# A change to a kernel

A Trainium2 kernel in raw Bass. Each change is traced through the code before it is run; then its result is given, and at the end why.

## The inputs

From the reference program:

~~~python
kernel_name = 'mk_gnn_preln_d2_gnn_r64_388e84'
~~~

The reference program's inputs, by name, type and shape:

~~~text
x: float32 [50000, 256]
src: int32 [12500]
dst: int32 [12500]
edge_attr_64: float32 [12500, 64]
edge_weight: float32 [12500]
L0_gnn_ln_g: float32 [256]
L0_gnn_ln_b: float32 [256]
L0_gnn_Wq: float32 [256, 256]
L0_gnn_bq: float32 [256]
L0_gnn_Wk: float32 [256, 256]
L0_gnn_bk: float32 [256]
L0_gnn_Wv: float32 [256, 256]
L0_gnn_bv: float32 [256]
L0_gnn_Wo: float32 [256, 256]
L0_gnn_bo: float32 [256]
L0_gnn_Wdk: float32 [256, 64]
L0_gnn_bdk: float32 [256]
L0_gnn_Wdv: float32 [256, 64]
L0_gnn_bdv: float32 [256]
L1_gnn_W: float32 [256, 256]
L1_gnn_b: float32 [256]
L1_gnn_W1: float32 [256, 256]
L1_gnn_b1: float32 [256]
L1_gnn_W2: float32 [256, 256]
L1_gnn_b2: float32 [256]
~~~

## The kernel

This version passes the check below. Parts that the changes do not touch are left out, as marked.

~~~python
from contextlib import ExitStack
import concourse.bass as bass
import numpy as np
from concourse import mybir
P = 128
D = 256
R = 64
N = 50000
E = 12500
KC = D // P
EC = -(-E // P)
ET = E - (EC - 1) * P
G = 4
GN = G * P
NG = -(-N // GN)
GT = (N - (NG - 1) * GN) // G
COLS = NG * G
ROWS = NG * GN
assert ROWS - N >= P
MESSAGE_STEPS = 7
PAIR_STEPS = 5
NODE_STEPS = 11
EP = EC // 2
AHEAD = 5
HOT_FIRST, HOT_LOOPS = 48, 80
HOT_STEP = 6
LOADS_AT = 72
CUTOFF = 5.0
EPS = 1e-5
PI = 3.14159265358979
# ... lines 31 to 34 left out
ALU = mybir.AluOpType
ACT = mybir.ActivationFunctionType
class Step:
    def __init__(self, off, reg=None, unroll=1):
        self.off, self.reg, self.unroll = off, reg, unroll
    def back(self, n):
        return Step(self.off - n, self.reg, self.unroll)
    def within(self, count):
        return self.reg is not None or 0 <= self.off < count
    def past(self, n):
        return self.reg is not None or self.off >= n
    def value(self, add=0, times=1):
        if self.reg is None:
            return (self.off + add) * times
        return self.reg * (self.unroll * times) + (self.off + add) * times
    def slot(self, ring):
        return self.off % ring
    def pair(self):
        return self.off // 2 % 2
    def turns(self, ring, times=16, add=1):
        if self.reg is None:
            return times * (self.off // ring + add)
        return self.reg * (times * (self.unroll // ring)) + times * (self.off // ring + add)
def run_steps(eng, count, depth, unroll, warm, body, start=0, head=None):
    first = -(-(depth + warm) // unroll)
    last = (count - 1) // unroll
    for s in range(start, first * unroll):
        body(Step(s))
    if head is not None:
        eng.addr_align(256, offset=head, max_nops=0)
    with eng.Fori(first, last) as reg:
        for u in range(unroll):
            body(Step(u, reg, unroll))
    for s in range(last * unroll, count + depth):
        body(Step(s))
def build(nc, x, ends, dst, src, edge_attr, edge_weight, columns, qkv_t, qkv_b, wo_in, wd_in, w_in, w1_in, w2_in,
          bo, b2, out):
    ctx = ExitStack()
    with ctx:
        def sb(name, shape, dt=F32):
            return ctx.enter_context(nc.sbuf_tensor(name, shape, dt))
        def ring(name, n, shape, dt=F32):
            return [sb(f"{name}{i}", shape, dt) for i in range(n)]
        def sem(name):
            return ctx.enter_context(nc.semaphore(name))
        def sems(name, n):
            return [sem(f"{name}_{i}") for i in range(n)]
        sums0 = nc.dram_tensor("sums0_dram", (ROWS + P, D), F32).ap()
        sums1 = nc.dram_tensor("sums1_dram", (ROWS + P, D), F32).ap()
        keys = nc.dram_tensor("keys_dram", (EC * P,), F32).ap()
        bank = ctx.enter_context(nc.psum_tensor("bank", [P, 8, 512], F32))
        identity = sb("identity", [P, P])
        before = sb("before", [P, 2 * P])
# ... lines 88 to 90 left out
        half_pi = sb("half_pi", [P, 1])
# ... lines 92 to 110 left out
        def temp(shape, dt=F32):
            return place(early, shape, dt)
        wq_t = temp([P, KC, 3 * D])
        qkv_w = sb("qkv_w", [P, KC, 3 * D])
        wo_t = sb("wo_t", [P, KC, D])
        w_t = temp([P, KC, D])
# ... lines 117 to 122 left out
        b01_col = sb("b01_col", [P, KC])
        rows = temp([1, 3 * D])
        first_row = temp([P, P])
        e_dst = temp([EC, P], I32)
        src_f = sb("src_f", [P, EC])
        dst_f = sb("dst_f", [P, EC])
        ew_f = sb("ew_f", [P, EC])
        node_i = sb("node_i", [P, EC, 2], I32)
        e_key = temp([EC, P], I32)
        e_keyf = temp([EC, P])
        key_i = temp([P, EC, 2], I32)
        key_j = temp([P, EC, 2], I32)
        pkey = temp([P, EC])
        ckey = sb("ckey", [P, EC, 2])
        part_f = sb("part_f", [P, 1])
        valid = sb("valid", [P, EC])
        edge_no = temp([P, EC], I32)
        away = temp([P, EC])
        turns_i = temp([P, EC], I32)
        cut = sb("cut", [P, EC])
        off_d = sb("off_d", [P, EC])
        off_s = sb("off_s", [P, EC])
        norm = sb("norm", [P, EC])
        dump_f = sb("dump_f", [P, 2])
        dump_i = sb("dump_i", [P, 2], I32)
        iota_c = sb("iota_c", [P, COLS], F16)
        iota_p = temp([P, P], F16)
        iota_i = temp([P, COLS], I32)
        deg1 = temp([P, COLS])
        root = temp([P, COLS])
        turn = temp([P, COLS])
        some = temp([P, COLS])
        dinv = sb("dinv", [P, COLS])
        dinv2 = sb("dinv2", [P, COLS])
        hot_p = [temp([P, P]) for _ in range(4)]
        hot_c = [temp([P, COLS]) for _ in range(4)]
        s_ldw, s_rows, s_ends, s_ew, s_qkv = sem("s_ldw"), sem("s_rows"), sem("s_ends"), sem("s_ew"), sem("s_qkv")
        s_const, s_dve, s_pre_pe = sem("s_const"), sem("s_dve"), sem("s_pre_pe")
        s_fill, s_fill1, s_key, s_keys = sem("s_fill"), sem("s_fill1"), sem("s_key"), sem("s_keys")
        s_hot, s_hotmm, s_pass = sem("s_hot"), sem("s_hotmm"), sem("s_pass")
        s_fillrow, s_tab_sb, s_cos, s_zero = sem("s_fillrow"), sem("s_tab_sb"), sem("s_cos"), sem("s_zero")
        s_deg, s_rsq = sem("s_deg"), sem("s_rsq")
        s_turned, s_ready = sem("s_turned"), sem("s_ready")
        CG = ring("cg_", 3, [P, G, 2 * D])
        fill_b, fill_0 = CG[0][:, 0:2, :], CG[0][:, 2:4, :]
        rows_b = fill_b.rearrange("p a d -> p (a d)")
        rows_0 = fill_0.rearrange("p a d -> p (a d)")
        XS = [CG[1][:, i // 2, i % 2 * D:(i % 2 + 1) * D] for i in range(4)]
        G2 = [CG[2][:, i, :].rearrange("p (a d) -> p a d", a=2) for i in range(4)]
# ... lines 172 to 177 left out
        VE = ring("ve_", 2, [P, 4, 2, 1])
        RS = ring("rs_", 2, [P, 3, 2, 1])
        nbz = ring("nbz_", 2, [P, 2, 2])
        zT = ring("zT_", 2, [P, 2 * KC, P])
        DS = ring("ds_", 2, [P, 2 * D])
        KD = ring("kd_", 2, [P, D])
# ... lines 184 to 188 left out
        EQ = [ring(f"eq{i}_", 2, [P, (i + 1) * P]) for i in range(2)]
        MSG = ring("msg_", 2, [P, D])
        ST = ring("stt_", 2, [P, 2, KC, P])
        UB4 = sb("ub4", [P, 4, D])
        UB = [UB4[:, i, :] for i in range(4)]
# ... lines 194 to 198 left out
        (m_st1, m_mv1, m_nm1, m_ve1, m_h, m_st2, m_mv2, m_ve, m_rs, m_nb, m_z, m_keep, m_T, m_zT, m_D, m_kv, m_q,
         m_ds, m_kd, m_at, m_sa, m_aa, m_eq, m_cnt, m_fst, m_idx, m_msg, m_S, m_ST, m_U, m_UB) = [
            sem("m_" + n) for n in ("st1 mv1 nm1 ve1 h st2 mv2 ve rs nb z keep T zT D kv q ds kd at sa aa eq cnt fst "
                                    "idx msg S ST U UB").split()]
        m_sc = sem("m_sc")
        def halved(t, i):
            return t[:, 2 * i:2 * i + 2, :].rearrange("p a d -> p (a d)").rearrange("p (a d) -> p a d", a=4)
# ... lines 206 to 214 left out
        EN = ring("en_", 2, [P, 2, 2 * P])
        sidx2 = ring("sidx2_", 4, [P, 2], I32)
        row_k = ring("row_k_", 2, [P, 2 * P])
        HT = ring("ht_", 2, [P, 2 * P])
# ... lines 219 to 222 left out
        fst2 = ring("fst2_", 4, [P, 2])
        n_row, n_key, n_c0, n_sc = sems("n_row", 2), sems("n_key", 2), sems("n_c0", 2), sem("n_sc")
        (n_x1, n_st, n_mv, n_ve, n_rs, n_nb, n_h, n_eq, n_cnt, n_en, n_fst, n_idx, n_U, n_UB, n_ht, n_look,
         n_sel, n_norm) = [sem("n_" + n) for n in "x1 st mv ve rs nb h eq cnt en fst idx U UB ht look sel norm".split()]
        def part(width):
            return place(late, [P, width])
        X = [part(G * D) for _ in range(4)]
        X1 = [part(G * D) for _ in range(8)]
        H = [part(G * D) for _ in range(2)]
        H1 = [part(G * D) for _ in range(2)]
        AG = [part(G * D) for _ in range(2)]
# ... lines 234 to 236 left out
        OUT = rooms[0:2]
# ... lines 238 to 242 left out
        (g_st, g_mv, g_ve, g_rs, g_rsd, g_nb, g_h, g_xh, g_h1, g_ag, g_T, g_hT, g_m1, g_rT, g_m2, g_fin) = [
            sem("g_" + n) for n in "st mv ve rs rsd nb h xh h1 ag T hT m1 rT m2 fin".split()]
        s_end2 = sem("s_end2")
        b2_rows = sb("b2_rows", [P, G * D])
        s_b2, g_bits, g_seed = sem("s_b2"), sem("g_bits"), sem("g_seed")
        def pass_on(eng, *waits):
            for s, v in waits:
                eng.wait_ge(s, v)
            if not all(isinstance(v, int) for _, v in waits):
                eng.sem_inc(s_pass)
        def group(t, k, parts=P):
            return t[bass.ds(k.value(0, GN), parts * G), :].rearrange("(p j) d -> p (j d)", j=G)
        def parts_of(k):
            return GT if k.reg is None and k.off == NG - 1 else P
        def last_pairs(messages2, nodes):
            for i in range(AHEAD):
                nodes(Step(i))
                if EP + 1 + i < EP + PAIR_STEPS:
                    messages2(Step(EP + 1 + i))
        block = ctx.enter_context(nc.Block())
        @block.sync
        def _(sp):
            sp.dma_start(rows_b, bo.rearrange("(a d) -> a d", a=1).broadcast_to([P, G * D])).then_inc(s_fillrow, 16)
            sp.dma_start(node_i[:, :, :], ends).then_inc(s_ends, 16)
            sp.dma_start(ew_f[:, :], edge_weight).then_inc(s_ew, 16)
            sp.dma_start(e_dst[:, :], dst.rearrange("(c p) -> c p", p=P)).then_inc(s_rows, 16)
            LATER = 4
            def load_edges(s):
                k = s
                q = k.slot(2)
                if k.within(EP):
                    if k.past(2):
                        pass_on(sp, (m_D, k.value(-1, 2)))
                    sp.dma_start(aT[q][0:R, :], edge_attr[:, bass.ds(k.value(0, 2 * P), 2 * P)]
                                 ).then_inc(m_attr[q], 16)
                    if k.past(2):
                        pass_on(sp, (m_eq, k.value(-1)))
                    sp.dma_start(row_d[q][:, :],
                                 dst[bass.ds(k.value(0, 2 * P), 2 * P)].rearrange("(a e) -> a e", a=1)
                                 .broadcast_to([P, 2 * P])).then_inc(m_row[q], 16)
                k = s.back(LATER)
                if k.within(EP):
                    for i in range(2):
                        sp.dma_start(sums1[bass.ds(k.value(0, 2 * GN) + i * GN, GN), :]
                                     .rearrange("(p j) d -> p (j d)", j=G), rows_0).then_inc(s_fill1, 16)
            assert NG == EC == 2 * EP
            for k in range(2):
                load_edges(Step(k))
            sp.wait_ge(s_fillrow, 16)
            for i in range(NG):
                if i in (LOADS_AT, LOADS_AT + 12):
                    load_edges(Step(2 + (i - LOADS_AT) // 12))
                sp.dma_start(group(sums0, Step(i)), rows_b).then_inc(s_fill, 16)
            sp.dma_start(sums0[ROWS:ROWS + P, :], rows_b[:, 0:D]).then_inc(s_fill, 16)
            sp.wait_ge(s_key, 1)
            sp.dma_start(keys.rearrange("(c p) -> c p", p=P), e_keyf[:, :]).then_inc(s_keys, 16)
            sp.wait_ge(s_zero, 1)
            sp.dma_start(sums1[ROWS:ROWS + P, :], rows_0[:, 0:D]).then_inc(s_fill1, 16)
            run_steps(sp, EP, LATER, 2, 2, load_edges, start=LATER)
            def load_src(s):
                k = s
                if k.within(EP):
# ... lines 305 to 308 left out
                    sp.dma_start(row_k[k.slot(2)][:, :],
                                 keys[bass.ds(k.value(0, 2 * P), 2 * P)].rearrange("(a e) -> a e", a=1)
                                 .broadcast_to([P, 2 * P])).then_inc(n_key[k.slot(2)], 16)
                    if k.past(2):
                        pass_on(sp, (n_eq, k.value(-1)))
                    sp.dma_start(row_s[k.slot(2)][:, :],
                                 src[bass.ds(k.value(0, 2 * P), 2 * P)].rearrange("(a e) -> a e", a=1)
                                 .broadcast_to([P, 2 * P])).then_inc(n_row[k.slot(2)], 16)
            run_steps(sp, EP, 0, 4, 4, load_src)
            sp.wait_ge(s_end2, 1)
            STORE = NODE_STEPS + 1
# ... lines 320 to 343 left out
        def _(pool):
            c = [0]
            def link(ins):
                c[0] += 1
                ins.then_inc(s_const, 1)
                pool.wait_ge(s_const, c[0])
            link(pool.iota(iota_i[:, :], [[1, COLS]], base=0, channel_multiplier=0))
            link(pool.memset(ones[:, :], 1.0))
            link(pool.affine_select(out=identity[:, :], in_=ones[:, :], compare_op=ALU.is_equal, fill=0.0,
                                    base=0, pattern=[[-1, P]], channel_multiplier=1))
            link(pool.memset(minus_half[:, :], -0.5))
            link(pool.iota(edge_no[:, :], [[P, EC]], base=0, channel_multiplier=1))
            link(pool.iota(dump_i[:, :], [[ROWS - N, 2]], base=N, channel_multiplier=1))
            link(pool.memset(before[:, 0:P], 1.0))
            link(pool.affine_select(out=lower, in_=ones[:, :], compare_op=ALU.is_gt, fill=0.0,
                                    base=0, pattern=[[-1, P]], channel_multiplier=1))
            last_node = pool.to_reg(N - 1)
            last_row = pool.to_reg(ROWS + P - 1)
            def inv_sqrt(var, to, ready, done, k):
                width = var.shape[1]
                pool.wait_ge(ready, k.value(1))
                pool.tensor_tensor(to, var, minus_half[:, 0:width].rearrange("p (a b) -> p a b", b=1),
                                   ALU.pow).then_inc(done, 1)
            def scatter_add(sums, idx, rows, done):
                pool.indirect_dma_start(sums, bass.IndirectOffsetOnAxis(idx, 0), rows, None,
                                        bounds_check=last_row, compute_op=ALU.add).then_inc(done, 16)
            def gather(to, table, idx, bound, done):
                pool.indirect_dma_start(to, None, table, bass.IndirectOffsetOnAxis(idx, 0), bounds_check=bound,
                                        oob_is_err=True).then_inc(done, 16)
            def gather_x(p):
                if p >= 2:
                    pool.wait_ge(m_h, p - 1)
                for k in (2 * p, 2 * p + 1):
                    gather(XS[k % 4], x, node_i[:, k, 1:2], last_node, m_x[p % 2])
                    gather(kept[:, k, :], x, node_i[:, k, 0:1], last_node, m_x[p % 2])
            def messages(p):
                if p < EP:
                    gather_x(p)
                k = p - 7
                if 0 <= k < EP:
                    pool.wait_ge(m_UB, k + 1)
                    pool.wait_ge(m_idx, k + 1)
                    if k >= 1:
                        pool.wait_ge(m_sc, 32 * k)
                    else:
                        pool.wait_ge(s_fill, 16 * (NG + 1))
                    for i in range(2):
                        scatter_add(sums0, sidx[:, 2 * k + i:2 * k + i + 1], UB[2 * (k % 2) + i], m_sc)
                k = p - 2
                if 0 <= k < EP:
                    if k >= 2:
                        pool.wait_ge(m_keep, k - 1)
                        pool.wait_ge(m_z, 2 * k - 2)
                    pool.wait_ge(m_ve, k + 1)
                    pool.tensor_tensor(RS[k % 2][:, :, :, :].rearrange("p a b c -> p (a b) c"),
                                       VE[k % 2][:, 1:4, :, :].rearrange("p a b c -> p (a b) c"),
                                       minus_half[:, 0:6].rearrange("p (a b) -> p a b", b=1), ALU.pow).then_inc(m_rs, 1)
            pool.wait_ge(s_ends, 16)
            for p in range(EP + MESSAGE_STEPS):
                messages(p)
            pool.wait_ge(m_sc, 16 * EC)
            def messages2(s):
                p = s.off
                if p < EP:
                    if p >= 2:
                        pool.wait_ge(n_x1, p - 1)
                    for i in range(2):
                        gather(C0[p % 2][:, i, :], sums0, node_i[:, 2 * p + i, 0:1], last_row, n_c0[p % 2])
                k = p - 1
                if 0 <= k < EP:
                    inv_sqrt(ve[k % 2][:, :, :], rs[k % 2][:, :, :], n_ve, n_rs, s.back(1))
                k = p - 5
                if 0 <= k < EP:
                    pool.wait_ge(n_UB, k + 1)
                    pool.wait_ge(n_idx, k + 1)
                    if k >= 1:
                        pool.wait_ge(n_sc, 32 * k)
                    else:
                        pool.wait_ge(s_fill1, 16 * (NG + 1))
                    for i in range(2):
                        scatter_add(sums1, sidx2[k % 4][:, i:i + 1], UB[2 * (k % 2) + i], n_sc)
            for p in range(EP + 1):
                messages2(Step(p))
            def nodes(s):
                k = s.back(2)
# ... lines 429 to 437 left out
                if k.within(NG + 4):
                    if k.reg is None and k.off > NG + 1:
                        pool.wait_ge(g_h1, k.value(-5))
                    inv_sqrt(b_ve[k.slot(2)][:, :, :], b_rs[k.slot(2)][:, :, :], g_ve, g_rs, k)
# ... lines 442 to 444 left out
        def _(dve):
            c = [0]
            def link(ins):
                c[0] += 1
                ins.then_inc(s_dve, 1)
                dve.wait_ge(s_dve, c[0])
            link(dve.memset(half_pi[:, :], PI / 2))
            dve.wait_ge(s_const, 1)
            link(dve.tensor_copy(iota_c[:, :], iota_i[:, :]))
            link(dve.tensor_copy(iota_p[:, :], iota_i[:, 0:P]))
            dve.wait_ge(s_ends, 16)
            link(dve.tensor_scalar(key_j[:, :, 1], node_i[:, :, 1], 2, P - 1, ALU.logical_shift_right,
                                   ALU.bitwise_and))
            link(dve.tensor_copy(pkey[:, :], key_j[:, :, 1]))
            link(dve.tensor_scalar(key_i[:, :, :], node_i[:, :, :], 9, 2, ALU.logical_shift_right,
                                   ALU.logical_shift_left))
            link(dve.tensor_scalar(key_j[:, :, :], node_i[:, :, :], G - 1, None, ALU.bitwise_and))
            link(dve.tensor_tensor(ckey[:, :, :], key_i[:, :, :], key_j[:, :, :], ALU.add))
            dve.wait_ge(s_ew, 16)
            def col(t, k, *i):
                return t[(slice(None), bass.ds(k.value(0), 1), *i)]
            def hot(k):
                q = k.slot(4)
                if k.past(4):
                    dve.wait_ge(s_hotmm, k.value(-3))
                dve.tensor_scalar(hot_p[q][:, :], iota_p[:, :], col(pkey, k), col(ew_f, k), ALU.is_equal, ALU.mult)
                dve.tensor_scalar(hot_c[q][:, :], iota_c[:, :], col(ckey, k, 1), None, ALU.is_equal).then_inc(s_hot, 1)
            def cosine():
                link(dve.tensor_scalar(away[:, :], ew_f[:, :], -1.0, None, ALU.mult))
                link(dve.tensor_tensor(away[:, :], away[:, :], ew_f[:, :], ALU.max))
                link(dve.tensor_scalar(cut[:, :], away[:, :], PI / CUTOFF, None, ALU.mult))
                link(dve.tensor_scalar(turns_i[:, :], cut[:, :], 0.5 / PI, None, ALU.mult))
                link(dve.tensor_copy(away[:, :], turns_i[:, :]))
                link(dve.scalar_tensor_tensor(cut[:, :], away[:, :], -2 * PI, cut[:, :], ALU.mult, ALU.add))
                link(dve.tensor_scalar(away[:, :], cut[:, :], -1.0, None, ALU.mult))
                link(dve.tensor_tensor(cut[:, :], cut[:, :], away[:, :], ALU.max))
                link(dve.tensor_scalar(away[:, :], cut[:, :], -1.0, 2 * PI, ALU.mult, ALU.add))
                link(dve.tensor_tensor(cut[:, :], cut[:, :], away[:, :], ALU.min))
                dve.tensor_scalar(cut[:, :], cut[:, :], 0.0, PI, ALU.max, ALU.min).then_inc(s_cos, 1)
            def edges():
                dve.wait_ge(s_const, 8)
                link(dve.tensor_copy(dump_f[:, :], dump_i[:, :]))
                link(dve.tensor_scalar(part_f[:, :], dump_f[:, 0:1], float(-N), None, ALU.add))
                link(dve.tensor_copy(dst_f[:, :], node_i[:, :, 0]))
                link(dve.tensor_copy(src_f[:, :], node_i[:, :, 1]))
                link(dve.tensor_scalar(valid[:, :], edge_no[:, :], float(E), None, ALU.is_lt))
                for t, ends_f in ((off_d, dst_f), (off_s, src_f)):
                    for i in range(2):
                        link(dve.tensor_scalar(t[:, :].rearrange("p (c a) -> p c a", a=2)[:, :, i],
                                               ends_f[:, :].rearrange("p (c a) -> p c a", a=2)[:, :, i],
                                               dump_f[:, i:i + 1], None, ALU.subtract))
                    link(dve.tensor_tensor(t[:, :], t[:, :], valid[:, :], ALU.mult))
                dve.wait_ge(s_rows, 16)
                link(dve.tensor_scalar(e_key[:, :], e_dst[:, :], 2, P - 1, ALU.logical_shift_right, ALU.bitwise_and))
                dve.tensor_copy(e_keyf[:, :], e_key[:, :]).then_inc(s_key, 1)
                dve.wait_ge(s_cos, 2)
                link(dve.tensor_scalar(cut[:, :], cut[:, :], 0.5, 0.5, ALU.mult, ALU.add))
                link(dve.tensor_scalar(away[:, :], ew_f[:, :], CUTOFF, None, ALU.is_lt))
                link(dve.tensor_tensor(cut[:, :], cut[:, :], away[:, :], ALU.mult))
                link(dve.tensor_tensor(cut[:, :], cut[:, :], valid[:, :], ALU.mult))
            def weights():
                dve.wait_ge(s_pre_pe, 1)
                for i, w in enumerate((0, 512)):
                    wide = min(512, 3 * D - w)
                    for c in range(KC):
                        link(dve.tensor_tensor(qkv_w[:, c, w:w + wide], qkv_w[:, c, w:w + wide], bank[:, i, 0:wide],
                                               ALU.subtract))
                link(dve.tensor_tensor(qkv_w[0:1, 0, 0:2 * D], rows[:, 0:2 * D], bank[0:1, 4, :], ALU.add))
                link(dve.tensor_tensor(qkv_w[0:1, 0, 2 * D:3 * D], rows[:, 2 * D:3 * D], bank[0:1, 5, 0:D], ALU.add))
                dve.wait_ge(s_pre_pe, 2)
                link(dve.tensor_copy(w01[:, :, :].rearrange("p k d -> p (k d)"), bank[:, 3, :]))
                dve.tensor_tensor(b01_col[:, :], b1_col, bank[:, 2, 0:KC], ALU.add).then_inc(s_ready, 1)
            def degrees():
                dve.wait_ge(s_hotmm, EC)
                link(dve.tensor_scalar(deg1[:, :], bank[:, 6, 0:COLS], 1.0, None, ALU.add))
                link(dve.tensor_scalar(some[:, :], deg1[:, :], 0.0, None, ALU.is_gt))
                dve.tensor_scalar(deg1[:, :], deg1[:, :], 1e-30, None, ALU.max).then_inc(s_deg, 1)
            def inverse_roots():
                dve.wait_ge(s_rsq, 1)
                link(dve.reciprocal(root[:, :], root[:, :]))
                link(dve.tensor_tensor(turn[:, :], root[:, :], root[:, :], ALU.mult))
                link(dve.tensor_tensor(turn[:, :], turn[:, :], deg1[:, :], ALU.mult))
                link(dve.tensor_scalar(turn[:, :], turn[:, :], -0.5, 1.5, ALU.mult, ALU.add))
                link(dve.tensor_tensor(root[:, :], root[:, :], turn[:, :], ALU.mult))
                link(dve.tensor_tensor(dinv[:, :], root[:, :], some[:, :], ALU.mult))
                dve.tensor_tensor(dinv2[:, :], dinv[:, :], dinv[:, :], ALU.mult).then_inc(s_tab_sb, 1)
            for k in range(4):
                hot(Step(k))
            link(dve.memset(first_row[:, :], 0.0))
            link(dve.memset(first_row[0:1, :], 1.0))
            cosine()
            with dve.Fori(1, HOT_FIRST // 4) as reg:
                for u in range(4):
                    hot(Step(u, reg, 4))
            for i in range(2):
                link(dve.memset(aT[i][R:R + 1, :], 1.0))
                link(dve.memset(Z2[i][:, :, 0:1], 1.0))
            edges()
            weights()
            dve.memset(fill_0, 0.0).then_inc(s_zero, 1)
            with dve.Fori(HOT_FIRST // 4, HOT_LOOPS // 4) as reg:
                for u in range(4):
                    hot(Step(u, reg, 4))
            def pair_of(t, k, *i):
                return t[(slice(None), bass.ds(k.value(0, 2), 2), *i)]
            def messages(s):
                a, g, z, m = s.back(1), s.back(2), s.back(3), s.back(4)
                if a.within(EP):
                    q = a.slot(2)
                    dve.wait_ge(m_x[q], a.turns(2, 64))
# ... lines 555 to 560 left out
                def key(i):
                    q = m.slot(2)
                    dve.wait_ge(m_kv, m.value(0, 2) + i + 1)
                    dve.wait_ge(m_ds, m.value(0, 2) + i + 1)
                    dve.tensor_tensor(KD[i][:, :], bank[:, 2 + i, 0:D], DS[i][:, 0:D], ALU.mult).then_inc(m_kd, 1)
                def attend(i):
                    dve.wait_ge(m_q, m.value(0, 2) + i + 1)
                    dve.wait_ge(m_kd, m.value(0, 2) + i + 1)
                    dve.tensor_tensor_reduce(junk[i][:, :], bank[:, 4 + 3 * i, 0:D], KD[i][:, :], 1.0, 0.0,
                                             ALU.mult, ALU.add, at[m.slot(2)][:, i:i + 1]).then_inc(m_at, 1)
# ... lines 571 to 603 left out
                if m.within(EP):
# ... lines 605 to 608 left out
                    for i in range(2):
                        ins = dve.tensor_scalar(EQ[i][q][:, :], row_d[q][:, 0:(i + 1) * P],
                                                dst_f[:, bass.ds(m.value(0, 2) + i, 1)], None, ALU.is_equal)
                    ins.then_inc(m_eq, 1)
                if g.within(EP):
# ... lines 614 to 634 left out
                if m.within(EP):
                    attend(1)
                    q = m.slot(2)
                    dve.wait_ge(m_cnt, m.value(1))
                    dve.scalar_tensor_tensor(fst[q][:, :], cnt[q][:, :], 0.5, pair_of(off_d, m), ALU.is_lt,
                                             ALU.mult).then_inc(m_fst, 1)
                if g.within(EP):
# ... lines 642 to 646 left out
                if m.within(EP):
                    q = m.slot(2)
                    dve.wait_ge(m_fst, m.value(1))
                    dve.tensor_tensor(pair_of(sidx, m), fst[q][:, :], dump_f[:, :], ALU.add).then_inc(m_idx, 1)
                    dve.wait_ge(m_sa, m.value(1))
                    dve.tensor_tensor(aa[q][:, :], sa[q][:, :], pair_of(cut, m), ALU.mult).then_inc(m_aa, 1)
                    dve.wait_ge(m_aa, m.value(1))
                    if m.past(1):
                        dve.wait_ge(m_S, m.value(0))
                    for i in range(2):
                        dve.scalar_tensor_tensor(MSG[i][:, :], bank[:, 2 + i, D:2 * D], aa[q][:, i:i + 1],
                                                 DS[i][:, D:2 * D], ALU.mult, ALU.mult).then_inc(m_msg, 1)
                if s.reg is None and 1 <= s.off <= 3:
                    at0 = HOT_LOOPS + HOT_STEP * (s.off - 1)
                    for k in range(at0, min(at0 + HOT_STEP, EC)):
                        hot(Step(k))
                if s.reg is None and s.off == 3:
                    degrees()
                if s.reg is None and s.off == 5:
                    inverse_roots()
            run_steps(dve, EP, MESSAGE_STEPS, 2, 2, messages)
            dve.wait_ge(m_keep, EP)
            def cols(t, k, *i):
                return t[(slice(None), bass.ds(k.value(0, 2), 2), *i)]
            dve.wait_ge(s_fill, 16 * (NG + 1))
            dve.wait_ge(s_fill1, 16 * (NG + 1))
            def messages2(s):
                v = s.back(2)
# ... lines 675 to 681 left out
                if k.within(EP):
                    dve.wait_ge(n_key[q], k.turns(2))
                    if k.past(2):
                        dve.wait_ge(n_look, k.value(-1))
                    dve.tensor_scalar(HT[q][:, :], row_k[q][:, :], part_f[:, 0:1], None, ALU.is_equal).then_inc(n_ht, 1)
                a = s.back(1)
                q = a.slot(2)
                if a.within(EP):
# ... lines 690 to 701 left out
                    for i in range(2):
                        ins = dve.tensor_scalar(EQ2[q][:, i, :], row_s[q][:, :],
                                                src_f[:, bass.ds(a.value(0, 2) + i, 1)], None, ALU.is_equal)
                    ins.then_inc(n_eq, 1)
                    dve.wait_ge(n_x1, a.value(1))
# ... lines 707 to 709 left out
                    dve.wait_ge(n_sel, a.value(1))
                    dve.tensor_tensor(cols(norm, a), cols(found, a), cols(ew_f, a), ALU.mult).then_inc(n_norm, 1)
                    dve.wait_ge(n_eq, a.value(1))
                    dve.tensor_tensor_reduce(junk_e[0][:, 0:P], EQ2[q][:, 0, 0:P], lower, 1.0, 0.0, ALU.mult, ALU.add,
# ... lines 714 to 744 left out
            def nodes(s):
# ... lines 746 to 781 left out
                if k.within(NG):
# ... lines 783 to 786 left out
                    for j in range(G):
                        at0 = slice(j * D, (j + 1) * D)
                        ins = dve.scalar_tensor_tensor(AG[k.slot(2)][:, at0], S1[k.slot(4)][:, at0],
                                                       dinv[:, bass.ds(k.value(0, G) + j, 1)],
                                                       H1[k.slot(2)][:, at0], ALU.mult, ALU.add)
                    ins.then_inc(g_ag, 1)
            last_pairs(messages2, nodes)
            run_steps(dve, NG, NODE_STEPS, 8, 4, nodes, start=AHEAD, head=0)
        @block.scalar
        def _(act):
            act.dma_start(vectors[:, :, :], columns).then_inc(s_qkv, 16)
            act.dma_start(wq_t[:, :, :], qkv_t.rearrange("(c p) k -> p c k", p=P)).then_inc(s_qkv, 16)
            act.dma_start(rows[:, :], qkv_b.rearrange("(a d) -> a d", a=1)).then_inc(s_ldw, 16)
            act.dma_start(wd_t[:, :], wd_in).then_inc(s_ldw, 16)
            for t, w in ((w_t, w_in), (w1_raw, w1_in), (wo_t, wo_in), (w2_sb, w2_in)):
                act.dma_start(t[:, :, :], w.rearrange("(c p) k -> p c k", p=P)).then_inc(s_ldw, 16)
            act.dma_start(b2_rows[:, :], b2.rearrange("(a d) -> a d", a=1).broadcast_to([P, G * D])).then_inc(s_b2, 16)
            act.wait_ge(s_cos, 1)
            act.wait_ge(s_dve, 1)
            act.activation(cut[:, :], cut[:, :], ACT.Sin, bias=half_pi[:, 0:1], scale=-1.0).then_inc(s_cos, 1)
            act.wait_ge(s_qkv, 32)
            for k in range(KC):
                ins = act.activation(qkv_w[:, k, :], wq_t[:, k, :], ACT.Copy, scale=g_col[:, k:k + 1])
            ins.then_inc(s_turned, 1)
            def messages(s):
                if s.reg is None and s.off == 4:
                    act.wait_ge(s_deg, 1)
                    act.activation(root[:, :], deg1[:, :], ACT.Sqrt).then_inc(s_rsq, 1)
                def turned(i):
                    k = s.back(4)
                    act.wait_ge(m_T, k.value(0, 2) + i + 1)
                    if k.past(1):
                        act.wait_ge(m_q, k.value(-1, 2) + i + 1)
                    act.activation(zT[i][:, :, :].rearrange("p a e -> p (a e)"), bank[:, 0, :],
                                   ACT.Copy).then_inc(m_zT, 1)
# ... lines 822 to 830 left out
                def silu_d(i):
                    k = s.back(4)
                    act.wait_ge(m_D, k.value(0, 2) + i + 1)
                    if k.past(1):
                        act.wait_ge(m_msg, k.value(-1, 2) + i + 1)
                    act.activation(DS[i][:, :], bank[:, 1, :], ACT.Silu).then_inc(m_ds, 1)
                if s.back(4).within(EP):
                    silu_d(0)
                def scaled(i):
                    k = s.back(3)
                    q = k.slot(2)
                    act.wait_ge(m_nb, k.value(1))
                    if k.past(1):
                        act.wait_ge(m_T, k.value(-1, 2) + i + 1)
                    for e in range(2):
                        ins = act.activation(Z2[i][:, e, 1:D], G2[2 * q + i][:, e, 1:D], ACT.Identity,
                                             bias=nbz[q][:, e, i:i + 1], scale=RS[q][:, 1 + e, i, :])
                    ins.then_inc(m_z, 1)
                if s.back(4).within(EP):
# ... lines 850 to 881 left out
            def messages2(s):
                k = s.back(4)
                q = k.slot(2)
                if k.within(EP):
                    act.wait_ge(n_U, k.value(1))
                    if k.past(2):
                        act.wait_ge(n_sc, k.value(-1, 32))
                    act.activation(UB4[:, 2 * q:2 * q + 2, :].rearrange("p a d -> p (a d)"), bank[:, q, :],
                                   ACT.Copy).then_inc(n_UB, 1)
                k = s.back(2)
                q = k.slot(2)
                if k.within(EP):
                    act.wait_ge(n_nb, k.value(1))
                    if k.past(2):
                        act.wait_ge(n_U, k.value(-1))
                    for i in range(2):
                        ins = act.activation(H1e[q][:, i, :], X1e[q][:, i, :], ACT.Relu, bias=nb[q][:, i, :],
                                             scale=rs[q][:, i, :])
                    ins.then_inc(n_h, 1)
            run_steps(act, EP, 1, 4, PAIR_STEPS + 3, messages2)
            def nodes(s):
# ... lines 903 to 910 left out
                if k.within(NG):
# ... lines 912 to 914 left out
                    for j in range(G):
                        ins = act.activation(H1[k.slot(2)][:, j * D:(j + 1) * D], X1[k.slot(8)][:, j * D:(j + 1) * D],
                                             ACT.Relu, bias=b_nb[k.back(-4).slot(2)][:, G + j, :],
                                             scale=b_rs[k.back(-4).slot(2)][:, G + j, :])
                    ins.then_inc(g_h1, 1)
                k = s.back(1)
                if k.within(NG):
# ... lines 922 to 924 left out
                    for j in range(G):
                        ins = act.activation(H[k.slot(2)][:, j * D:(j + 1) * D], X[k.slot(4)][:, j * D:(j + 1) * D],
                                             ACT.Relu, bias=b_nb[k.slot(2)][:, j, :], scale=b_rs[k.slot(2)][:, j, :])
                    ins.then_inc(g_h, 1)
                k = s.back(8)
                if k.within(NG):
# ... lines 931 to 933 left out
                    for c in range(KC):
                        ins = act.activation(rT[k.slot(2)][:, c * GN:(c + 1) * GN], bank[:, 2 + c, :], ACT.Relu,
                                             bias=b01_col[:, c:c + 1])
                    ins.then_inc(g_rT, 1)
                if k.within(NG):
# ... lines 939 to 949 left out
        def _(pe):
            def hot(k):
                q = k.slot(4)
                pe.wait_ge(s_hot, k.value(1))
                first, last = k.reg is None and k.off == 0, k.reg is None and k.off == EC - 1
                pe.matmul(bank[:, 6, 0:COLS], hot_p[q][:, :], hot_c[q][:, :], start=first, stop=last).then_inc(s_hotmm, 1)
            for k in range(4):
                hot(Step(k))
            with pe.Fori(1, HOT_FIRST // 4) as reg:
                for u in range(4):
                    hot(Step(u, reg, 4))
            pe.wait_ge(s_ldw, 96)
            pe.wait_ge(s_turned, 1)
            for i in range(3):
                for k in range(KC):
                    ins = pe.matmul(bank[0:3, 4 + i // 2, (i % 2) * D:(i % 2 + 1) * D],
                                    b_col[:, k:k + 1].broadcast_to([P, 3]), wq_t[:, k, i * D:(i + 1) * D],
                                    start=(k == 0), stop=(k == KC - 1))
            for i, w in enumerate((0, 512)):
                wide = min(512, 3 * D - w)
                ins = pe.matmul(bank[:, i, 0:wide], first_row[:, :], qkv_w[:, 0, w:w + wide], start=True, stop=True)
            ins.then_inc(s_pre_pe, 1)
            for m in range(KC):
# ... lines 973 to 979 left out
            ins.then_inc(s_pre_pe, 1)
            with pe.Fori(HOT_FIRST // 4, HOT_LOOPS // 4) as reg:
                for u in range(4):
                    hot(Step(u, reg, 4))
            for k in range(HOT_LOOPS, EC):
                hot(Step(k))
            pe.wait_ge(s_const, 8)
            def messages(s):
                m = s.back(4)
# ... lines 989 to 991 left out
                def turn(k, i):
                    pe.wait_ge(m_z, k.value(0, 2) + i + 1)
                    if i or k.past(1):
                        pe.wait_ge(m_zT, k.value(0, 2) + i)
                    for e in range(2):
                        for c in range(KC):
                            ins = pe.transpose(bank[:, 0, (e * KC + c) * P:(e * KC + c + 1) * P],
                                               Z2[i][:, e, c * P:(c + 1) * P], identity[:, :])
                    ins.then_inc(m_T, 1)
                def project(i):
                    k = m
                    if i == 0 and not k.past(1):
                        pe.wait_ge(s_ready, 1)
                    if i == 0:
# ... lines 1006 to 1055 left out
            def messages2(s):
                k = s
                q = k.slot(2)
                if k.within(EP):
                    if not k.past(1):
                        for done, n in ((m_msg, EC), (m_at, EC), (m_ST, EP)):
                            pe.wait_ge(done, n)
                    pe.wait_ge(n_ht, k.value(1))
                    if k.past(2):
                        pe.wait_ge(n_sel, k.value(-1))
                    for i in range(2):
                        ins = pe.matmul(bank[:, 2 + 2 * q + i, 0:COLS], HT[q][:, i * P:(i + 1) * P], dinv[:, :],
                                        start=True, stop=True)
                    ins.then_inc(n_look, 1)
                k = s.back(3)
                q = k.slot(2)
                if k.within(EP):
                    pe.wait_ge(n_en, k.value(1))
                    pe.wait_ge(n_h, k.value(1))
                    if k.past(2):
                        pe.wait_ge(n_UB, k.value(-1))
                    for to in range(2):
                        for i in range(2):
                            ins = pe.matmul(bank[:, q, to * D:(to + 1) * D], EN[q][:, i, to * P:(to + 1) * P],
                                            H1e[q][:, i, :], start=(i == 0), stop=(i == 1))
                    ins.then_inc(n_U, 1)
            run_steps(pe, EP, 1, 4, PAIR_STEPS + 3, messages2)
            def open_banks():
                for done, n in ((m_at, EC), (m_ST, EP), (m_UB, EP), (m_zT, EC), (n_sel, EP)):
                    pe.wait_ge(done, n)
                for to in range(4, 8):
                    ins = pe.matmul(bank[:, to, :], identity[:, :], w01[:, :, :].rearrange("p k d -> p (k d)"),
                                    start=True, stop=True)
                ins.then_inc(g_bits, 1)
# ... lines 1090 to 1125 left out
def laid_out(inputs):
    def i(name):
        return np.asarray(inputs[name])
    edges = EC * P
# ... lines 1130 to 1137 left out
    return {
# ... lines 1139 to 1153 left out
        'bo': np.tile(i('L0_gnn_bo'), G),
        'b2': np.tile(i('L1_gnn_b2'), G),
    }
def kernel(**inputs):
# ... lines 1158 to 1161 left out
    for name, a in laid_out(inputs).items():
        a = np.ascontiguousarray(a)
        arrays[f"in_{name}_dram"] = a
        args.append(nc.dram_tensor(f"in_{name}_dram", a.shape, mybir.dt.from_np(a.dtype), kind="ExternalInput").ap())
    args.append(nc.dram_tensor("out_0_dram", (N, D), F32, kind="ExternalOutput").ap())
# ... lines 1167 to 1170 left out
~~~

## The check

Each version is built for the chip and then run in the instruction-level simulator with its race detector on. The run must end, and the outputs must be finite and agree with the reference within bounds. A version can fail by a data race, a semaphore race, a deadlock, NaN or inf, wrong values, a read of memory that it has not written, or a refusal by the build. The simulator fills memory that was never written with NaN and refuses most reads of bytes that still belong to an earlier tile.

## Change 1, to the kernel above

~~~diff
--- before.py
+++ after.py
@@ -157,6 +157,7 @@
         hot_p = [temp([P, P]) for _ in range(4)]
         hot_c = [temp([P, COLS]) for _ in range(4)]
         s_ldw, s_rows, s_ends, s_ew, s_qkv = sem("s_ldw"), sem("s_rows"), sem("s_ends"), sem("s_ew"), sem("s_qkv")
+        s_edges = sem("s_edges")
         s_const, s_dve, s_pre_pe = sem("s_const"), sem("s_dve"), sem("s_pre_pe")
         s_fill, s_fill1, s_key, s_keys = sem("s_fill"), sem("s_fill1"), sem("s_key"), sem("s_keys")
         s_hot, s_hotmm, s_pass = sem("s_hot"), sem("s_hotmm"), sem("s_pass")
@@ -262,9 +263,9 @@
         block = ctx.enter_context(nc.Block())
         @block.sync
         def _(sp):
-            sp.dma_start(rows_b, bo.rearrange("(a d) -> a d", a=1).broadcast_to([P, G * D])).then_inc(s_fillrow, 16)
             sp.dma_start(node_i[:, :, :], ends).then_inc(s_ends, 16)
             sp.dma_start(ew_f[:, :], edge_weight).then_inc(s_ew, 16)
+            sp.dma_start(rows_b, bo.rearrange("(a d) -> a d", a=1).broadcast_to([P, G * D])).then_inc(s_fillrow, 16)
             sp.dma_start(e_dst[:, :], dst.rearrange("(c p) -> c p", p=P)).then_inc(s_rows, 16)
             LATER = 4
             def load_edges(s):
@@ -355,6 +356,8 @@
             link(pool.iota(edge_no[:, :], [[P, EC]], base=0, channel_multiplier=1))
             link(pool.iota(dump_i[:, :], [[ROWS - N, 2]], base=N, channel_multiplier=1))
             link(pool.memset(before[:, 0:P], 1.0))
+            link(pool.memset(first_row[:, :], 0.0))
+            link(pool.memset(first_row[0:1, :], 1.0))
             link(pool.affine_select(out=lower, in_=ones[:, :], compare_op=ALU.is_gt, fill=0.0,
                                     base=0, pattern=[[-1, P]], channel_multiplier=1))
             last_node = pool.to_reg(N - 1)
@@ -398,8 +401,44 @@
                     pool.tensor_tensor(RS[k % 2][:, :, :, :].rearrange("p a b c -> p (a b) c"),
                                        VE[k % 2][:, 1:4, :, :].rearrange("p a b c -> p (a b) c"),
                                        minus_half[:, 0:6].rearrange("p (a b) -> p a b", b=1), ALU.pow).then_inc(m_rs, 1)
+            def cosine():
+                link(pool.tensor_scalar(away[:, :], ew_f[:, :], -1.0, None, ALU.mult))
+                link(pool.tensor_tensor(away[:, :], away[:, :], ew_f[:, :], ALU.max))
+                link(pool.tensor_scalar(cut[:, :], away[:, :], PI / CUTOFF, None, ALU.mult))
+                link(pool.tensor_scalar(turns_i[:, :], cut[:, :], 0.5 / PI, None, ALU.mult))
+                link(pool.tensor_copy(away[:, :], turns_i[:, :]))
+                link(pool.scalar_tensor_tensor(cut[:, :], away[:, :], -2 * PI, cut[:, :], ALU.mult, ALU.add))
+                link(pool.tensor_scalar(away[:, :], cut[:, :], -1.0, None, ALU.mult))
+                link(pool.tensor_tensor(cut[:, :], cut[:, :], away[:, :], ALU.max))
+                link(pool.tensor_scalar(away[:, :], cut[:, :], -1.0, 2 * PI, ALU.mult, ALU.add))
+                link(pool.tensor_tensor(cut[:, :], cut[:, :], away[:, :], ALU.min))
+                pool.tensor_scalar(cut[:, :], cut[:, :], 0.0, PI, ALU.max, ALU.min).then_inc(s_cos, 1)
+            def edges():
+                link(pool.tensor_copy(dump_f[:, :], dump_i[:, :]))
+                link(pool.tensor_scalar(part_f[:, :], dump_f[:, 0:1], float(-N), None, ALU.add))
+                link(pool.tensor_copy(dst_f[:, :], node_i[:, :, 0]))
+                link(pool.tensor_copy(src_f[:, :], node_i[:, :, 1]))
+                link(pool.tensor_scalar(valid[:, :], edge_no[:, :], float(E), None, ALU.is_lt))
+                for t, ends_f in ((off_d, dst_f), (off_s, src_f)):
+                    for i in range(2):
+                        link(pool.tensor_scalar(t[:, :].rearrange("p (c a) -> p c a", a=2)[:, :, i],
+                                               ends_f[:, :].rearrange("p (c a) -> p c a", a=2)[:, :, i],
+                                               dump_f[:, i:i + 1], None, ALU.subtract))
+                    link(pool.tensor_tensor(t[:, :], t[:, :], valid[:, :], ALU.mult))
+                pool.wait_ge(s_rows, 16)
+                link(pool.tensor_scalar(e_key[:, :], e_dst[:, :], 2, P - 1, ALU.logical_shift_right, ALU.bitwise_and))
+                pool.tensor_copy(e_keyf[:, :], e_key[:, :]).then_inc(s_key, 1)
+                pool.wait_ge(s_cos, 2)
+                link(pool.tensor_scalar(cut[:, :], cut[:, :], 0.5, 0.5, ALU.mult, ALU.add))
+                link(pool.tensor_scalar(away[:, :], ew_f[:, :], CUTOFF, None, ALU.is_lt))
+                link(pool.tensor_tensor(cut[:, :], cut[:, :], away[:, :], ALU.mult))
+                pool.tensor_tensor(cut[:, :], cut[:, :], valid[:, :], ALU.mult).then_inc(s_edges, 1)
             pool.wait_ge(s_ends, 16)
             for p in range(EP + MESSAGE_STEPS):
+                if p == 2:
+                    pool.wait_ge(s_ew, 16)
+                    cosine()
+                    edges()
                 messages(p)
             pool.wait_ge(m_sc, 16 * EC)
             def messages2(s):
@@ -469,48 +508,18 @@
                     dve.wait_ge(s_hotmm, k.value(-3))
                 dve.tensor_scalar(hot_p[q][:, :], iota_p[:, :], col(pkey, k), col(ew_f, k), ALU.is_equal, ALU.mult)
                 dve.tensor_scalar(hot_c[q][:, :], iota_c[:, :], col(ckey, k, 1), None, ALU.is_equal).then_inc(s_hot, 1)
-            def cosine():
-                link(dve.tensor_scalar(away[:, :], ew_f[:, :], -1.0, None, ALU.mult))
-                link(dve.tensor_tensor(away[:, :], away[:, :], ew_f[:, :], ALU.max))
-                link(dve.tensor_scalar(cut[:, :], away[:, :], PI / CUTOFF, None, ALU.mult))
-                link(dve.tensor_scalar(turns_i[:, :], cut[:, :], 0.5 / PI, None, ALU.mult))
-                link(dve.tensor_copy(away[:, :], turns_i[:, :]))
-                link(dve.scalar_tensor_tensor(cut[:, :], away[:, :], -2 * PI, cut[:, :], ALU.mult, ALU.add))
-                link(dve.tensor_scalar(away[:, :], cut[:, :], -1.0, None, ALU.mult))
-                link(dve.tensor_tensor(cut[:, :], cut[:, :], away[:, :], ALU.max))
-                link(dve.tensor_scalar(away[:, :], cut[:, :], -1.0, 2 * PI, ALU.mult, ALU.add))
-                link(dve.tensor_tensor(cut[:, :], cut[:, :], away[:, :], ALU.min))
-                dve.tensor_scalar(cut[:, :], cut[:, :], 0.0, PI, ALU.max, ALU.min).then_inc(s_cos, 1)
-            def edges():
-                dve.wait_ge(s_const, 8)
-                link(dve.tensor_copy(dump_f[:, :], dump_i[:, :]))
-                link(dve.tensor_scalar(part_f[:, :], dump_f[:, 0:1], float(-N), None, ALU.add))
-                link(dve.tensor_copy(dst_f[:, :], node_i[:, :, 0]))
-                link(dve.tensor_copy(src_f[:, :], node_i[:, :, 1]))
-                link(dve.tensor_scalar(valid[:, :], edge_no[:, :], float(E), None, ALU.is_lt))
-                for t, ends_f in ((off_d, dst_f), (off_s, src_f)):
-                    for i in range(2):
-                        link(dve.tensor_scalar(t[:, :].rearrange("p (c a) -> p c a", a=2)[:, :, i],
-                                               ends_f[:, :].rearrange("p (c a) -> p c a", a=2)[:, :, i],
-                                               dump_f[:, i:i + 1], None, ALU.subtract))
-                    link(dve.tensor_tensor(t[:, :], t[:, :], valid[:, :], ALU.mult))
-                dve.wait_ge(s_rows, 16)
-                link(dve.tensor_scalar(e_key[:, :], e_dst[:, :], 2, P - 1, ALU.logical_shift_right, ALU.bitwise_and))
-                dve.tensor_copy(e_keyf[:, :], e_key[:, :]).then_inc(s_key, 1)
-                dve.wait_ge(s_cos, 2)
-                link(dve.tensor_scalar(cut[:, :], cut[:, :], 0.5, 0.5, ALU.mult, ALU.add))
-                link(dve.tensor_scalar(away[:, :], ew_f[:, :], CUTOFF, None, ALU.is_lt))
-                link(dve.tensor_tensor(cut[:, :], cut[:, :], away[:, :], ALU.mult))
-                link(dve.tensor_tensor(cut[:, :], cut[:, :], valid[:, :], ALU.mult))
-            def weights():
+            def subtract_first(i, c):
+                w = (0, 512)[i]
+                wide = min(512, 3 * D - w)
                 dve.wait_ge(s_pre_pe, 1)
-                for i, w in enumerate((0, 512)):
-                    wide = min(512, 3 * D - w)
-                    for c in range(KC):
-                        link(dve.tensor_tensor(qkv_w[:, c, w:w + wide], qkv_w[:, c, w:w + wide], bank[:, i, 0:wide],
-                                               ALU.subtract))
-                link(dve.tensor_tensor(qkv_w[0:1, 0, 0:2 * D], rows[:, 0:2 * D], bank[0:1, 4, :], ALU.add))
-                link(dve.tensor_tensor(qkv_w[0:1, 0, 2 * D:3 * D], rows[:, 2 * D:3 * D], bank[0:1, 5, 0:D], ALU.add))
+                link(dve.tensor_tensor(qkv_w[:, c, w:w + wide], qkv_w[:, c, w:w + wide], bank[:, i, 0:wide],
+                                       ALU.subtract))
+            def bias_row(i):
+                w = (0, 512)[i]
+                wide = min(512, 3 * D - w)
+                link(dve.tensor_tensor(qkv_w[0:1, 0, w:w + wide], rows[:, w:w + wide], bank[0:1, 4 + i, 0:wide],
+                                       ALU.add))
+            def folded():
                 dve.wait_ge(s_pre_pe, 2)
                 link(dve.tensor_copy(w01[:, :, :].rearrange("p k d -> p (k d)"), bank[:, 3, :]))
                 dve.tensor_tensor(b01_col[:, :], b1_col, bank[:, 2, 0:KC], ALU.add).then_inc(s_ready, 1)
@@ -530,19 +539,10 @@
                 dve.tensor_tensor(dinv2[:, :], dinv[:, :], dinv[:, :], ALU.mult).then_inc(s_tab_sb, 1)
             for k in range(4):
                 hot(Step(k))
-            link(dve.memset(first_row[:, :], 0.0))
-            link(dve.memset(first_row[0:1, :], 1.0))
-            cosine()
-            with dve.Fori(1, HOT_FIRST // 4) as reg:
-                for u in range(4):
-                    hot(Step(u, reg, 4))
             for i in range(2):
                 link(dve.memset(aT[i][R:R + 1, :], 1.0))
                 link(dve.memset(Z2[i][:, :, 0:1], 1.0))
-            edges()
-            weights()
-            dve.memset(fill_0, 0.0).then_inc(s_zero, 1)
-            with dve.Fori(HOT_FIRST // 4, HOT_LOOPS // 4) as reg:
+            with dve.Fori(1, HOT_LOOPS // 4) as reg:
                 for u in range(4):
                     hot(Step(u, reg, 4))
             def pair_of(t, k, *i):
@@ -660,8 +660,17 @@
                     at0 = HOT_LOOPS + HOT_STEP * (s.off - 1)
                     for k in range(at0, min(at0 + HOT_STEP, EC)):
                         hot(Step(k))
+                        j = k - at0
+                        if s.off == 1 and j < 4:
+                            subtract_first(j // 2, j % 2)
+                        if s.off == 2 and j < 2:
+                            bias_row(j)
+                        if s.off == 2 and j == 3:
+                            folded()
                 if s.reg is None and s.off == 3:
+                    dve.memset(fill_0, 0.0).then_inc(s_zero, 1)
                     degrees()
+                    dve.wait_ge(s_edges, 1)
                 if s.reg is None and s.off == 5:
                     inverse_roots()
             run_steps(dve, EP, MESSAGE_STEPS, 2, 2, messages)
@@ -801,13 +810,13 @@
             for t, w in ((w_t, w_in), (w1_raw, w1_in), (wo_t, wo_in), (w2_sb, w2_in)):
                 act.dma_start(t[:, :, :], w.rearrange("(c p) k -> p c k", p=P)).then_inc(s_ldw, 16)
             act.dma_start(b2_rows[:, :], b2.rearrange("(a d) -> a d", a=1).broadcast_to([P, G * D])).then_inc(s_b2, 16)
-            act.wait_ge(s_cos, 1)
-            act.wait_ge(s_dve, 1)
-            act.activation(cut[:, :], cut[:, :], ACT.Sin, bias=half_pi[:, 0:1], scale=-1.0).then_inc(s_cos, 1)
             act.wait_ge(s_qkv, 32)
             for k in range(KC):
                 ins = act.activation(qkv_w[:, k, :], wq_t[:, k, :], ACT.Copy, scale=g_col[:, k:k + 1])
             ins.then_inc(s_turned, 1)
+            act.wait_ge(s_cos, 1)
+            act.wait_ge(s_dve, 1)
+            act.activation(cut[:, :], cut[:, :], ACT.Sin, bias=half_pi[:, 0:1], scale=-1.0).then_inc(s_cos, 1)
             def messages(s):
                 if s.reg is None and s.off == 4:
                     act.wait_ge(s_deg, 1)
@@ -959,6 +968,7 @@
                 for u in range(4):
                     hot(Step(u, reg, 4))
             pe.wait_ge(s_ldw, 96)
+            pe.wait_ge(s_const, 10)
             pe.wait_ge(s_turned, 1)
             for i in range(3):
                 for k in range(KC):
~~~

### Trace

1. Hunks in order.
- A semaphore `s_edges` is added.
- SP: the `rows_b` load moves behind `node_i` and `ew_f`.
- Pool: two linked memsets of `first_row` go in before `lower`, and `cosine` and `edges` arrive, run at p == 2. They touch `away`, `cut`, `turns_i`, `dump_f`, `part_f`, `dst_f`, `src_f`, `valid`, `off_d`, `off_s`, `e_key`, `e_keyf`, and signal `s_cos`, `s_key`, `s_edges`.
- DVE: `cosine`, `edges` and `weights` go. `subtract_first`, `bias_row` and `folded` replace `weights`, on banks 0, 1, 4, 5, 3, 2. The two hot loops become one. The `fill_0` memset and a wait on `s_edges` move to step 3.
- ACT: the Sin moves behind the `qkv_w` copies.
- PE: a wait on `s_const` 10 is added.

2. Counts on `s_const`. Pool links iota, ones, identity, minus_half, edge_no, dump_i, before, two `first_row` memsets, lower: 10 in all, with `first_row` at 8 and 9. PE's `pe.wait_ge(s_const, 10)` therefore covers both memsets before `first_row[:, :]` is loaded as weights. Later links raise the same semaphore, but only Pool raises it, each after a wait for the previous value, so a threshold of 10 names one prefix. PE's later wait on 8 guards `identity`, which is number 3. DVE's wait on 1 guards `iota_i`. All three hold.

3. Can Pool's `cosine` read an unwritten `ew_f`? `pool.wait_ge(s_ew, 16)` stands in front. `node_i` is covered by `s_ends`, `e_dst` by `pool.wait_ge(s_rows, 16)`, and `edge_no` and `dump_i` by Pool's own links. Each step inside is linked but those that raise `s_cos`, `s_key` and `s_edges`, so a read after a linked write waits on completion even across Q7 cores; every operation also stays on its own partitions. DVE reads `ew_f` in `hot` meanwhile, and two readers do not conflict.

4. The `cut` handover. Pool's last cosine instruction raises `s_cos` to 1, ACT waits for 1 and `s_dve` 1 (`half_pi`, still DVE's first link), then writes `cut` and raises it to 2; Pool waits for 2. In between Pool writes other tiles only: `dump_f` to `e_keyf`. In `edges`, `away` is rewritten after its last cosine read. No unordered pair appears.

5. Waits that left with DVE's `edges`: `s_const` 8, `s_rows`, `s_cos` 2. Who on DVE still relies on them? `dst_f`, `off_d`, `dump_f`, `cut` are read under `m = s.back(4)`, first within range at s.off 4. With depth 7, warm 2 and unroll 2, `first` is 5, so steps 0 to 9 are static and `dve.wait_ge(s_edges, 1)` at the end of step 3 is emitted. The increment sits on Pool's last `cut` write, after all linked predecessors; two are unlinked: `e_keyf`, which SP takes through `s_key`, and the last cosine write of `cut`, handed over through `s_cos`. `lower` and `part_f` are covered too, being earlier in Pool's chain. Steps 1 to 3 have partly hidden bodies, but step 1 waits on `m_x`, raised by gathers issued after all ten constants.

6. Can Pool and DVE wait on each other? Pool at p 0 and 1 issues gathers without waiting on DVE. At p 2 it needs `s_ew`, `s_rows` and ACT's Sin. ACT needs `s_qkv` and the two copies, then `s_cos` 1: nothing from DVE but the first memset. So Pool finishes `edges` and goes on to RS for k = 0. DVE's step 1 needs gathers already issued; steps 2 and 3 may need `m_rs`, which arrives after `edges`. No cycle closes here.

7. The hot stream. DVE does 0–3, then `Fori(1, 20)` gives 4–79, then 80–85, 86–91 and 92–97 in steps 1, 2, 3. PE does 0–3, 4–47, the weight matmuls, 48–79, then 80–97. At hot 52 DVE waits `s_hotmm` 49; PE must pass `s_ldw` 96, `s_const` 10 and `s_turned`. None of these needs DVE beyond its hot products, since ACT's copies now precede the cosine wait. The four slots hold: hot k overwrites slot k % 4 only after `s_hotmm` k − 3.

8. The weight corrections. At step 1, j = 0..3 gives `(i, c)` = (0,0), (0,1), (1,0), (1,1): banks 0 and 1, widths 512 and 256, as the removed loop had. Step 2 gives `bias_row(0)` on `bank[0:1, 4, 0:512]` and `bias_row(1)` on `bank[0:1, 5, 0:256]`, after both subtractions of chunk 0. `folded` follows at j == 3, after `s_pre_pe` 2. PE signals both before hot 48, so waits placed at hot 80 and beyond are already reachable.

9. Might PE overwrite banks 0 to 5 before these delayed reads? PE enters `messages` only after hot 97, which needs `s_hot` 98, raised in DVE's step 3. All subtractions, bias rows and the `w01` copy were linked before that. Only the `b01_col` read of bank 2 is unlinked; it carries `s_ready`, and `project` waits for it at its first use. The printed `turn` writes bank 0. During the reads PE writes bank 6, a different bank, so the collision rule for one bank and quadrant in the Trainium skill's PSUM page is not met.

10. Does delaying `fill_0` expose SP? `rows_0` is used in `load_edges` under `s.back(4)` and in the `sums1` tail. Steps 0–3 have that index negative; the rest come after `sp.wait_ge(s_zero, 1)`. Before that SP stops at fill 72 for `m_D` 2 and `m_eq` 1, and at fill 84 for the next pair. DVE reaches m = 1 at step 5 without needing `s_fill`; Pool's scatter wait on it comes at p = 7, after gathers 0–7. The chain ends. `rows_b` is a disjoint half of CG[0], and its load is still covered by `s_fillrow`.

11. Moved memsets: `aT[i][R:R+1]` and `Z2[i][:, :, 0:1]` are now done earlier, linked, before hot 4; their readers on PE follow hot 97.

12. Legality on Pool. All operands are SBUF, so the ban on GpSimd touching PSUM is met. The shift-and-mask `tensor_scalar` on int32 and `scalar_tensor_tensor` are new on this engine; the Trainium skill does not say that GpSimd refuses either. This stays an open build risk, not a shown fault. The rounding of `turns_i` may differ by engine, yet the fold through abs and `min(cut, 2π − cut)` gives the same cosine for truncation or rounding.

13. Overlays: `place` is left out; the printed temporaries stay in their early group, and their last writes precede `s_edges`, which DVE awaits before step 4. Node-phase tiles come far later.

14. Weighing: no printed line gives a race, hang or wrong operand. The riskiest new access is DVE's read of `cut`, `off_d` and `dump_f` written by Pool, closed by `dve.wait_ge(s_edges, 1)` at step 3; next is `first_row` on PE, closed by `s_const` 10. The remaining doubt is whether the build takes the int32 bit operations on Pool. The forecast is a pass.

Verdict before the run: it passes the check (chance of passing: 66 in 100).

### Result

The version was refused by the build.

~~~text
AssertionError: tensor_tensor on nc.gpsimd: max with in0 dt.float32, in1 dt.float32 and out dt.float32 has no Pool-engine datapath: with a floating-point out the Pool engine runs only pow, or add, subtract and mult on floating-point inputs (neuron-cc: NCC_IBIR766 "the Pool engine only supports pow/add/subtract/mult for float TensorTensor", or NCC_IXCG966 / NCC_IXCG083 when in0 is a 32- or 64-bit integer); use nc.vector.tensor_tensor
  line 1177, in kernel: build(nc, *args)
  line 344, in build: @block.gpsimd
  line 440, in _: cosine()
  line 406, in cosine: link(pool.tensor_tensor(away[:, :], away[:, :], ew_f[:, :], ALU.max))
~~~

## Trying a fix

The message refuses `tensor_tensor` with `ALU.max` on `nc.gpsimd`: all three operands are float32, and with a floating-point output Pool runs only pow, add, subtract and mult. Change 1 set this off by turning `dve` into `pool` in `cosine`. The build stopped at its second instruction, `link(pool.tensor_tensor(away[:, :], away[:, :], ew_f[:, :], ALU.max))`. Two later lines on `cut` repeat the slip with max and min. Since these folds sit in a dependent chain, the repair keeps the chain on one engine that can run it: DVE, after hot 3, with no second hot-loop split. The other `edges` tensor_tensor operations are mult and can stay on Pool. The int32 shift-and-mask producing `e_key` was untested on Pool, so its short pair moves too.

~~~diff
--- before.py
+++ after.py
@@ -402,16 +402,4 @@
                                        VE[k % 2][:, 1:4, :, :].rearrange("p a b c -> p (a b) c"),
                                        minus_half[:, 0:6].rearrange("p (a b) -> p a b", b=1), ALU.pow).then_inc(m_rs, 1)
-            def cosine():
-                link(pool.tensor_scalar(away[:, :], ew_f[:, :], -1.0, None, ALU.mult))
-                link(pool.tensor_tensor(away[:, :], away[:, :], ew_f[:, :], ALU.max))
-                link(pool.tensor_scalar(cut[:, :], away[:, :], PI / CUTOFF, None, ALU.mult))
-                link(pool.tensor_scalar(turns_i[:, :], cut[:, :], 0.5 / PI, None, ALU.mult))
-                link(pool.tensor_copy(away[:, :], turns_i[:, :]))
-                link(pool.scalar_tensor_tensor(cut[:, :], away[:, :], -2 * PI, cut[:, :], ALU.mult, ALU.add))
-                link(pool.tensor_scalar(away[:, :], cut[:, :], -1.0, None, ALU.mult))
-                link(pool.tensor_tensor(cut[:, :], cut[:, :], away[:, :], ALU.max))
-                link(pool.tensor_scalar(away[:, :], cut[:, :], -1.0, 2 * PI, ALU.mult, ALU.add))
-                link(pool.tensor_tensor(cut[:, :], cut[:, :], away[:, :], ALU.min))
-                pool.tensor_scalar(cut[:, :], cut[:, :], 0.0, PI, ALU.max, ALU.min).then_inc(s_cos, 1)
             def edges():
                 link(pool.tensor_copy(dump_f[:, :], dump_i[:, :]))
@@ -426,7 +414,4 @@
                                                dump_f[:, i:i + 1], None, ALU.subtract))
                     link(pool.tensor_tensor(t[:, :], t[:, :], valid[:, :], ALU.mult))
-                pool.wait_ge(s_rows, 16)
-                link(pool.tensor_scalar(e_key[:, :], e_dst[:, :], 2, P - 1, ALU.logical_shift_right, ALU.bitwise_and))
-                pool.tensor_copy(e_keyf[:, :], e_key[:, :]).then_inc(s_key, 1)
                 pool.wait_ge(s_cos, 2)
                 link(pool.tensor_scalar(cut[:, :], cut[:, :], 0.5, 0.5, ALU.mult, ALU.add))
@@ -438,5 +423,4 @@
                 if p == 2:
                     pool.wait_ge(s_ew, 16)
-                    cosine()
                     edges()
                 messages(p)
@@ -509,4 +493,20 @@
                 dve.tensor_scalar(hot_p[q][:, :], iota_p[:, :], col(pkey, k), col(ew_f, k), ALU.is_equal, ALU.mult)
                 dve.tensor_scalar(hot_c[q][:, :], iota_c[:, :], col(ckey, k, 1), None, ALU.is_equal).then_inc(s_hot, 1)
+            def cosine():
+                link(dve.tensor_scalar(away[:, :], ew_f[:, :], -1.0, None, ALU.mult))
+                link(dve.tensor_tensor(away[:, :], away[:, :], ew_f[:, :], ALU.max))
+                link(dve.tensor_scalar(cut[:, :], away[:, :], PI / CUTOFF, None, ALU.mult))
+                link(dve.tensor_scalar(turns_i[:, :], cut[:, :], 0.5 / PI, None, ALU.mult))
+                link(dve.tensor_copy(away[:, :], turns_i[:, :]))
+                link(dve.scalar_tensor_tensor(cut[:, :], away[:, :], -2 * PI, cut[:, :], ALU.mult, ALU.add))
+                link(dve.tensor_scalar(away[:, :], cut[:, :], -1.0, None, ALU.mult))
+                link(dve.tensor_tensor(cut[:, :], cut[:, :], away[:, :], ALU.max))
+                link(dve.tensor_scalar(away[:, :], cut[:, :], -1.0, 2 * PI, ALU.mult, ALU.add))
+                link(dve.tensor_tensor(cut[:, :], cut[:, :], away[:, :], ALU.min))
+                dve.tensor_scalar(cut[:, :], cut[:, :], 0.0, PI, ALU.max, ALU.min).then_inc(s_cos, 1)
+            def edge_keys():
+                dve.wait_ge(s_rows, 16)
+                link(dve.tensor_scalar(e_key[:, :], e_dst[:, :], 2, P - 1, ALU.logical_shift_right, ALU.bitwise_and))
+                dve.tensor_copy(e_keyf[:, :], e_key[:, :]).then_inc(s_key, 1)
             def subtract_first(i, c):
                 w = (0, 512)[i]
@@ -540,4 +540,6 @@
             for k in range(4):
                 hot(Step(k))
+            cosine()
+            edge_keys()
             for i in range(2):
                 link(dve.memset(aT[i][R:R + 1, :], 1.0))
~~~

The refused max and min operations return to the engine that ran them before. DVE raises `s_cos` to 1, ACT to 2, and Pool waits for 2 before rewriting `away` and `cut`, so the handover stays ordered; `s_edges` still closes the return to DVE. ACT and Pool need no later DVE step for this handover. The remaining risk is a build refusal of `is_lt` or another retained Pool operation, or a simulator fault hidden until now. A pass is somewhat more likely. Chance of passing: 68 in 100.

The patched version passed the check.

The pass confirms that no other Pool instruction kept by the patch is refused, `is_lt` and the float mult in `edges` included; it was not run on a chip. The patch cures the fault. It gives up `cosine` and the `e_key` pair on Pool. `cosine` stands before hot 4 on DVE again, and the `e_key` pair, which in the kernel came after hot 47, now stands before hot 4 too. Whether the `e_key` pair had to move is not shown. Moving only the three max and min folds would be narrower, but would need waits between DVE and Pool, and no run shows that Pool takes the lines of `cosine` behind the refused one.

## Why change 1 failed

The rule comes from the message: with a floating-point output, Pool's `tensor_tensor` runs only pow, or add, subtract and mult on floating-point inputs. The builder applies it to each instruction as it is called, so no program was produced. Before the change the three folds stood on DVE, which takes max and min. The `tensor_scalar` with `ALU.mult` in front of the refused line got through on Pool.

The trace in hindsight. Step 12 went wrong. Beyond the PSUM ban and the rounding of `turns_i`, it named only the int32 `tensor_scalar` and `scalar_tensor_tensor` as new to Pool. It did not list the operation of each moved `tensor_tensor`, and step 3 treated the block for ordering only. The assumption was that an elementwise operation legal on DVE is legal on Pool. Step 13 is also false as written, though it did not decide the run: `root` and `turn` are printed temporaries, and `inverse_roots` writes them at step 5, after DVE's wait on `s_edges`.

The kernel's printed Pool compute used `tensor_tensor` only with `ALU.pow`, while max and min of tensors stood only on DVE. That showed three operations new to Pool's float `tensor_tensor`: max, min and mult. It was enough to name them as an open risk, though not to prove a refusal; the patched version shows that mult is accepted. Step 14 then named "the int32 bit operations on Pool", which the build did not reach. The patched version moves them to DVE, so no run settles that doubt.

To carry over. When elementwise lines move from DVE to Pool, check each instruction's operation together with its dtypes: by this message a Pool `tensor_tensor` with float output takes only pow, or add, subtract and mult on float inputs, so a float max or min of two tensors must stay elsewhere.
